# A change to a kernel

A Trainium2 kernel in Tile for eight cores. Each change is traced through the code before it is run; then its result is given, and at the end why.

## The inputs

From the reference program:

~~~python
kernel_name = 'mk_flamingo_gated_d1_seqx_r4_7b8cae'
~~~

The reference program's inputs, by name, type and shape, before any split over the cores:

~~~text
x: bfloat16 [4, 512, 512]
ctx_1024: bfloat16 [4, 512, 256]
g_xattn: bfloat16 [1]
g_ffn: bfloat16 [1]
L0_xattn_Wq: bfloat16 [128, 256]
L0_xattn_bq: bfloat16 [128]
L0_xattn_Wk: bfloat16 [128, 256]
L0_xattn_bk: bfloat16 [128]
L0_ffn_weight: bfloat16 [512, 512]
L0_ffn_gamma: bfloat16 [512]
L0_ffn_beta: bfloat16 [512]
L0_ffn_ln_weight: bfloat16 [512]
L0_ffn_ln_bias: bfloat16 [512]
~~~

## The kernel

This version passes the check below.

~~~python
import concourse.bass as bass
import concourse.tile as tile
from concourse import mybir
from concourse.libnrt import PhysicalAddress
from concourse.masks import make_identity
from concourse.replica_groups import logical_to_physical_core_id
from concourse.kernels.custom_comms.operand import get_peer_info
F32 = mybir.dt.float32
BF = mybir.dt.bfloat16
ACT = mybir.ActivationFunctionType
ALU = mybir.AluOpType
AX = mybir.AxisListType
P = 128
def input_shard_spec():
    return {
        "x": (("core_a", "core_b"), "hbm", None),
        "ctx_1024": (("core_a", "core_b"), None, None),
    }
def kernel(tc, ins, outs):
    nc = tc.nc
    x = ins["x"]
    ctx = ins["ctx_1024"]
    W = ins["L0_ffn_weight"]
    out = outs[0]
    from contextlib import ExitStack
    with ExitStack() as es:
        sb = es.enter_context(tc.sbuf_pool(name="sb", bufs=1))
        ps = es.enter_context(tc.psum_pool(name="ps", bufs=8))
        def pst(dt=F32, shape=None):
            return ps.tile(shape or [P, 512], dt, name="pt", tag="pt")
        ctx_sb = sb.tile([P, 4, 256], BF, name="ctx_sb")
        wq_sb = sb.tile([P, 256], BF, name="wq_sb")
        wk_sb = sb.tile([P, 256], BF, name="wk_sb")
        x_sb = sb.tile([P, 2, 512], BF, name="x_sb")
        w_sb = sb.tile([P, 4, 512], BF, name="w_sb")
        bq_sb = sb.tile([P, 1], BF, name="bq_sb")
        bk_sb = sb.tile([P, 1], BF, name="bk_sb")
        gam = sb.tile([P, 4], BF, name="gam")
        bet = sb.tile([P, 4], BF, name="bet")
        lnw_bc = sb.tile([P, 512], BF, name="lnw_bc")
        lnb_bc = sb.tile([P, 512], BF, name="lnb_bc")
        g2 = sb.tile([P, 2], BF, name="g2")
        nc.sync.dma_start(out=ctx_sb[:], in_=ctx[0].rearrange("(p j) c -> p j c", j=4))
        nc.scalar.dma_start(out=wq_sb[:], in_=ins["L0_xattn_Wq"][:, :])
        nc.scalar.dma_start(out=wk_sb[:], in_=ins["L0_xattn_Wk"][:, :])
        nc.sync.dma_start(out=x_sb[:], in_=x[0].rearrange("(p j) c -> p j c", j=2))
        nc.scalar.dma_start(out=bq_sb[:], in_=ins["L0_xattn_bq"][:].rearrange("(p o) -> p o", o=1))
        nc.scalar.dma_start(out=bk_sb[:], in_=ins["L0_xattn_bk"][:].rearrange("(p o) -> p o", o=1))
        nc.gpsimd.dma_start(out=g2[:, 0:1], in_=ins["g_xattn"][:].partition_broadcast(P))
        nc.gpsimd.dma_start(out=g2[:, 1:2], in_=ins["g_ffn"][:].partition_broadcast(P))
        nc.sync.dma_start(out=w_sb[:], in_=W.rearrange("(p j) k -> p j k", j=4))
        nc.gpsimd.dma_start(out=gam[:], in_=ins["L0_ffn_gamma"][:].rearrange("(p j) -> p j", j=4))
        nc.gpsimd.dma_start(out=bet[:], in_=ins["L0_ffn_beta"][:].rearrange("(p j) -> p j", j=4))
        nc.sync.dma_start(out=lnw_bc[:], in_=ins["L0_ffn_ln_weight"][:].partition_broadcast(P))
        nc.sync.dma_start(out=lnb_bc[:], in_=ins["L0_ffn_ln_bias"][:].partition_broadcast(P))
        ident = sb.tile([P, P], BF, name="ident")
        make_identity(nc, ident[:])
        ones_row = sb.tile([1, P], BF, name="ones_row")
        nc.gpsimd.memset(ones_row[:], 1.0)
        mhalf = sb.tile([P, 2], F32, name="mhalf")
        nc.gpsimd.memset(mhalf[:], -0.5)
        tg = sb.tile([P, 2], F32, name="tg")
        nc.scalar.activation(out=tg[:], in_=g2[:], func=ACT.Tanh)
        wT = sb.tile([P, 4, P], BF, name="wT")
        pw = pst(BF, [P, 4, P])
        for i, w in enumerate((wq_sb, wk_sb)):
            for c in range(2):
                nc.tensor.transpose(pw[:, 2 * i + c, :], w[:, c * P : (c + 1) * P], ident[:])
        nc.vector.tensor_copy(wT[:], pw[:])
        ctxT = sb.tile([P, 2, 4, P], BF, name="ctxT")
        for c in range(2):
            pc = pst(BF, [P, 4, P])
            for j in range(4):
                nc.tensor.transpose(pc[:, j, :], ctx_sb[:, j, c * P : (c + 1) * P], ident[:])
            nc.vector.tensor_copy(ctxT[:, c], pc[:])
        qT = sb.tile([P, 512], BF, name="qT")
        kT = sb.tile([P, 512], BF, name="kT")
        for i, (dst, b) in enumerate(((qT, bq_sb), (kT, bk_sb))):
            pq = pst()
            for c in range(2):
                nc.tensor.matmul(pq[:], lhsT=wT[:, 2 * i + c, :], rhs=ctxT[:, c], start=c == 0, stop=c == 1)
            nc.vector.tensor_scalar(out=dst[:], in0=pq[:], scalar1=b[:, 0:1], scalar2=None, op0=ALU.add)
        p_sb = sb.tile([P, 4, 512], BF, name="p_sb")
        nmax = sb.tile([P, 4], F32, name="nmax")
        ssum = sb.tile([P, 4], F32, name="ssum")
        rsum = sb.tile([P, 4], F32, name="rsum")
        diag = sb.tile([P, 4, P], BF, name="diag")
        for i in range(4):
            pe = pst()
            nc.tensor.matmul(pe[:], lhsT=qT[:, i * P : (i + 1) * P], rhs=kT[:], start=True, stop=True)
            nc.vector.tensor_reduce(out=nmax[:, i : i + 1], in_=pe[:], axis=AX.X, op=ALU.max, negate=True)
            nc.scalar.activation(
                out=p_sb[:, i, :], in_=pe[:], func=ACT.Exp, bias=nmax[:, i : i + 1], accum_out=ssum[:, i : i + 1]
            )
            nc.vector.reciprocal(rsum[:, i : i + 1], ssum[:, i : i + 1])
            nc.vector.tensor_scalar(
                out=diag[:, i, :], in0=ident[:], scalar1=rsum[:, i : i + 1], scalar2=None, op0=ALU.mult
            )
        xc = sb.tile([P, 2, 512], BF, name="xc")
        xs = sb.tile([P, 2, 512], BF, name="xs")
        xsT = sb.tile([P, 4, 2, P], BF, name="xsT")
        st = sb.tile([P, 2, 6], F32, name="st")
        mv = sb.tile([P, 2, 2], F32, name="mv")
        rs = sb.tile([P, 2], F32, name="rs")
        for i in range(2):
            nc.vector.bn_stats(st[:, i], x_sb[:, i])
            nc.vector.bn_aggr(mv[:, i], st[:, i])
        ve = sb.tile([P, 2], F32, name="ve")
        nc.vector.tensor_scalar(out=ve[:], in0=mv[:, :, 1], scalar1=1e-5, scalar2=None, op0=ALU.add)
        nc.gpsimd.tensor_tensor(out=rs[:], in0=ve[:], in1=mhalf[:], op=ALU.pow)
        nc.vector.tensor_scalar(out=rs[:], in0=rs[:], scalar1=tg[:, 0:1], scalar2=None, op0=ALU.mult)
        for i in range(2):
            nc.vector.tensor_scalar(
                out=xc[:, i], in0=x_sb[:, i], scalar1=mv[:, i, 0:1], scalar2=None, op0=ALU.subtract
            )
            nc.vector.tensor_scalar(
                out=xs[:, i],
                in0=x_sb[:, i],
                scalar1=mv[:, i, 0:1],
                scalar2=rs[:, i : i + 1],
                op0=ALU.subtract,
                op1=ALU.mult,
            )
        pxt = pst(BF, [P, 4, 2, P])
        for c in range(4):
            for i in range(2):
                nc.tensor.transpose(pxt[:, c, i, :], xs[:, i].rearrange("l (p j) -> l j p", j=4)[:, c, :], ident[:])
        nc.vector.tensor_copy(xsT[:], pxt[:])
        wmax = sb.tile([P, 1], F32, name="wmax")
        nc.vector.tensor_reduce(
            out=wmax[:], in_=w_sb[:].rearrange("p j k -> p (j k)"), axis=AX.X, op=ALU.max, apply_absolute_value=True
        )
        wmaxb = sb.tile([P, 1], BF, name="wmaxb")
        nc.vector.tensor_copy(wmaxb[:], wmax[:])
        pm = pst(BF, [1, P])
        nc.tensor.transpose(pm[:], wmaxb[:], ident[:])
        wm1 = sb.tile([1, 1], BF, name="wm1")
        nc.vector.tensor_reduce(out=wm1[:], in_=pm[:], axis=AX.X, op=ALU.max)
        pm2 = pst(F32, [P, 1])
        nc.tensor.matmul(pm2[:], lhsT=ones_row[:], rhs=wm1[:], start=True, stop=True)
        sc = sb.tile([P, 1], F32, name="sc")
        nc.vector.tensor_scalar(out=sc[:], in0=pm2[:], scalar1=tg[:, 1:2], scalar2=None, op0=ALU.mult)
        gs = sb.tile([P, 4], F32, name="gs")
        nc.vector.tensor_scalar(out=gs[:], in0=gam[:], scalar1=sc[:, 0:1], scalar2=None, op0=ALU.mult)
        sg = sb.tile([P, 4, 512], BF, name="sg")
        nc.scalar.activation(out=sg[:], in_=w_sb[:], func=ACT.Sign)
        sl = sb.tile([P, 4, 512], BF, name="sl")
        scr = sb.tile([P, 4, 512], BF, name="scr")
        cs = sb.tile([P, 4], F32, name="cs")
        bl = sb.tile([P, 4], F32, name="bl")
        gdiag = sb.tile([P, 4, P], BF, name="gdiag")
        slc = sb.tile([P, 4, 512], BF, name="slc")
        for j in range(4):
            nc.vector.scalar_tensor_tensor(
                out=sl[:, j], in0=sg[:, j], scalar=1.0, in1=lnw_bc[:], op0=ALU.mult, op1=ALU.mult,
                accum_out=cs[:, j : j + 1],
            )
            nc.vector.scalar_tensor_tensor(
                out=scr[:, j], in0=sg[:, j], scalar=1.0, in1=lnb_bc[:], op0=ALU.mult, op1=ALU.mult,
                accum_out=bl[:, j : j + 1],
            )
        nc.vector.tensor_scalar(out=cs[:], in0=cs[:], scalar1=1.0 / 512, scalar2=None, op0=ALU.mult)
        for j in range(4):
            nc.vector.tensor_scalar(
                out=slc[:, j], in0=sl[:, j], scalar1=cs[:, j : j + 1], scalar2=None, op0=ALU.subtract
            )
            nc.gpsimd.tensor_scalar(
                out=gdiag[:, j], in0=ident[:], scalar1=gs[:, j : j + 1],
                scalar2=float((1 + 1e-5) ** -0.5), op0=ALU.mult, op1=ALU.mult,
            )
        wfT = sb.tile([P, 4, 512], BF, name="wfT")
        for c in range(4):
            pf = pst()
            pv = pf[:].rearrange("k (p j) -> k j p", j=4)
            for j in range(4):
                nc.tensor.matmul(
                    pv[:, j, :], lhsT=slc[:, j, c * P : (c + 1) * P], rhs=gdiag[:, j], start=True, stop=True
                )
            nc.scalar.copy(wfT[:, c], pf[:])
        bcol = sb.tile([P, 4], F32, name="bcol")
        bt2 = sb.tile([P, 4], F32, name="bt2")
        bhl = sb.tile([P, 4, 2], BF, name="bhl")
        nc.vector.tensor_tensor(out=bcol[:], in0=bl[:], in1=gs[:], op=ALU.mult)
        nc.vector.tensor_scalar(out=bt2[:], in0=bet[:], scalar1=tg[:, 1:2], scalar2=None, op0=ALU.mult)
        nc.vector.tensor_tensor(out=bcol[:], in0=bcol[:], in1=bt2[:], op=ALU.add)
        nc.vector.tensor_copy(bhl[:, :, 0], bcol[:])
        nc.vector.tensor_tensor(out=bhl[:, :, 1], in0=bcol[:], in1=bhl[:, :, 0], op=ALU.subtract)
        pb = pst(F32, [2, 512])
        for j in range(4):
            nc.tensor.matmul(
                pb[:].rearrange("k (p j) -> k j p", j=4)[:, j, :], lhsT=bhl[:, j], rhs=ident[:], start=True, stop=True
            )
        brow = sb.tile([2, 512], BF, name="brow")
        nc.vector.tensor_copy(brow[:], pb[:])
        ones2 = sb.tile([2, P], BF, name="ones2")
        nc.gpsimd.memset(ones2[:], 1.0)
        pbb = pst()
        nc.tensor.matmul(pbb[:], lhsT=ones2[:], rhs=brow[:], start=True, stop=True)
        bias_bc = sb.tile([P, 512], F32, name="bias_bc")
        nc.scalar.copy(bias_bc[:], pbb[:])
        attT = sb.tile([P, 4, 512], BF, name="attT")
        for c in range(4):
            pa = pst()
            pv = pa[:].rearrange("n (p i) -> n i p", i=4)
            for i in range(4):
                nc.tensor.matmul(
                    pv[:, i, :], lhsT=p_sb[:, i, c * P : (c + 1) * P], rhs=diag[:, i], start=True, stop=True
                )
            if c % 2:
                nc.vector.tensor_copy(attT[:, c], pa[:])
            else:
                nc.scalar.copy(attT[:, c], pa[:])
        x1T = sb.tile([P, 4, 2, P], BF, name="x1T")
        for h in range(2):
            pt = pst(F32, [P, 2, 2, P])
            for cc in range(2):
                c = 2 * h + cc
                for k in range(4):
                    nc.tensor.matmul(
                        pt[:, cc], lhsT=attT[:, k, c * P : (c + 1) * P], rhs=xsT[:, k], start=k == 0, stop=False
                    )
                for i in range(2):
                    nc.tensor.matmul(
                        pt[:, cc, i], lhsT=xc[:, i, c * P : (c + 1) * P], rhs=ident[:], start=False, stop=i == 1
                    )
            if h:
                nc.vector.tensor_copy(x1T[:, 2 * h : 2 * h + 2], pt[:])
            else:
                nc.scalar.copy(x1T[:, 2 * h : 2 * h + 2], pt[:])
        x1b = sb.tile([P, 2, 512], F32, name="x1b")
        st2 = sb.tile([P, 2, 6], F32, name="st2")
        mv2 = sb.tile([P, 2, 2], F32, name="mv2")
        r2 = sb.tile([P, 2], F32, name="r2")
        mine = sb.tile([P, 2, 512], BF, name="mine")
        for i in range(2):
            p1 = pst()
            for k in range(4):
                nc.tensor.matmul(p1[:], lhsT=xsT[:, k, i], rhs=attT[:, k], start=k == 0, stop=False)
            nc.tensor.matmul(p1[:], lhsT=ident[:], rhs=x_sb[:, i], start=False, stop=True)
            nc.vector.bn_stats(st2[:, i], p1[:])
            nc.vector.bn_aggr(mv2[:, i], st2[:, i])
            nc.vector.tensor_scalar(
                out=r2[:, i : i + 1], in0=mv2[:, i, 1:2], scalar1=1e-10 / (1 + 1e-5), scalar2=None, op0=ALU.add
            )
            nc.gpsimd.tensor_tensor(out=r2[:, i : i + 1], in0=r2[:, i : i + 1], in1=mhalf[:, 0:1], op=ALU.pow)
            nc.vector.tensor_tensor(out=x1b[:, i], in0=p1[:], in1=bias_bc[:], op=ALU.add)
        gath = sb.tile([P, 8, 2, 512], BF, name="gath")
        with tc.collective(replica_groups=[list(range(8))], shared_outs=[gath[:]], sems=1) as cc:
            for i in range(2):
                pff = pst()
                for c in range(4):
                    nc.tensor.matmul(pff[:], lhsT=x1T[:, c, i], rhs=wfT[:, c], start=c == 0, stop=c == 3)
                nc.vector.scalar_tensor_tensor(
                    out=mine[:, i], in0=pff[:], scalar=r2[:, i : i + 1], in1=x1b[:, i], op0=ALU.mult, op1=ALU.add
                )
            for arm in tc.SwitchCoreId([mybir.EngineType.Pool, mybir.EngineType.SP], n=128):
                r = arm.logical % 8
                base = arm.logical - r
                pas = [PhysicalAddress.from_phys(logical_to_physical_core_id(base + q)) for q in range(8)]
                if r != 0:
                    info = get_peer_info(arm.pa, pas[0])
                    cc.remote_dma(
                        gath[:, r],
                        mine[:],
                        remote_sem=cc.sems[0],
                        pid=info.peer_pid,
                        routing_id=info.peer_routing_id,
                        dma_engine_mask=info.peer_dma_mask,
                    )
                else:
                    tot = sum(bin(get_peer_info(pas[q], pas[0]).peer_dma_mask).count("1") for q in range(1, 8))
                    cc.wait_entry_barrier(synchronizes=[gath[:]])
                    cc.wait_inc(cc.sems[0], tot, acquire=[gath[:]])
                    ov = out.rearrange("b (h p i) m -> (b h) p i m", h=2, i=2)
                    nc.sync.dma_start(out=ov[0], in_=mine[:])
                    for q in range(1, 8):
                        nc.sync.dma_start(out=ov[q], in_=gath[:, q])
~~~

## The check

Each version is built for the chip and then run in the instruction-level simulator with its race detector on. The run must end, and the outputs must be finite and agree with the reference within bounds. A version can fail by a data race, a semaphore race, a deadlock, NaN or inf, wrong values, a read of memory that it has not written, or a refusal by the build. The simulator fills memory that was never written with NaN and refuses most reads of bytes that still belong to an earlier tile. Tile gives a tile its slot at its first write; tiles of one tag take their slots in the order in which the code first writes them, while other ready work may be reordered; a deadlock over slots is found when the kernel is built.

## Change 1, to the kernel above

~~~diff
--- before.py
+++ after.py
@@ -1,91 +1,151 @@
+from contextlib import ExitStack
 import concourse.bass as bass
-import concourse.tile as tile
 from concourse import mybir
+from concourse.kernels.custom_comms.operand import get_peer_info
 from concourse.libnrt import PhysicalAddress
-from concourse.masks import make_identity
 from concourse.replica_groups import logical_to_physical_core_id
-from concourse.kernels.custom_comms.operand import get_peer_info
 F32 = mybir.dt.float32
 BF = mybir.dt.bfloat16
 ACT = mybir.ActivationFunctionType
 ALU = mybir.AluOpType
 AX = mybir.AxisListType
+ET = mybir.EngineType
 P = 128
+EPS = 1e-5
+SLAB = 520
 def input_shard_spec():
     return {
         "x": (("core_a", "core_b"), "hbm", None),
         "ctx_1024": (("core_a", "core_b"), None, None),
+        "L0_ffn_weight": (("core_b", "hbm"), None),
+        "L0_ffn_gamma": (("core_b", "hbm"),),
     }
+def bits(m):
+    return bin(m).count("1")
+def four(mask, k):
+    assert mask == 0xFFFF
+    return 0xF << (4 * k)
+class Arm:
+    def __init__(self, arm):
+        self.r = arm.logical % 8
+        self.h = self.r % 2
+        base = arm.logical - self.r
+        self.pas = [PhysicalAddress.from_phys(logical_to_physical_core_id(base + q)) for q in range(8)]
+        self.pa = arm.pa
+    def to(self, q):
+        return get_peer_info(self.pa, self.pas[q])
+    def mask(self, src, dst):
+        return get_peer_info(self.pas[src], self.pas[dst]).peer_dma_mask
 def kernel(tc, ins, outs):
     nc = tc.nc
-    x = ins["x"]
-    ctx = ins["ctx_1024"]
-    W = ins["L0_ffn_weight"]
+    x = ins["x"][0]
+    ctx = ins["ctx_1024"][0]
     out = outs[0]
-    from contextlib import ExitStack
     with ExitStack() as es:
         sb = es.enter_context(tc.sbuf_pool(name="sb", bufs=1))
         ps = es.enter_context(tc.psum_pool(name="ps", bufs=8))
-        def pst(dt=F32, shape=None):
+        def pst(shape=None, dt=F32):
             return ps.tile(shape or [P, 512], dt, name="pt", tag="pt")
-        ctx_sb = sb.tile([P, 4, 256], BF, name="ctx_sb")
-        wq_sb = sb.tile([P, 256], BF, name="wq_sb")
-        wk_sb = sb.tile([P, 256], BF, name="wk_sb")
-        x_sb = sb.tile([P, 2, 512], BF, name="x_sb")
-        w_sb = sb.tile([P, 4, 512], BF, name="w_sb")
-        bq_sb = sb.tile([P, 1], BF, name="bq_sb")
-        bk_sb = sb.tile([P, 1], BF, name="bk_sb")
-        gam = sb.tile([P, 4], BF, name="gam")
-        bet = sb.tile([P, 4], BF, name="bet")
-        lnw_bc = sb.tile([P, 512], BF, name="lnw_bc")
-        lnb_bc = sb.tile([P, 512], BF, name="lnb_bc")
-        g2 = sb.tile([P, 2], BF, name="g2")
-        nc.sync.dma_start(out=ctx_sb[:], in_=ctx[0].rearrange("(p j) c -> p j c", j=4))
-        nc.scalar.dma_start(out=wq_sb[:], in_=ins["L0_xattn_Wq"][:, :])
-        nc.scalar.dma_start(out=wk_sb[:], in_=ins["L0_xattn_Wk"][:, :])
-        nc.sync.dma_start(out=x_sb[:], in_=x[0].rearrange("(p j) c -> p j c", j=2))
-        nc.scalar.dma_start(out=bq_sb[:], in_=ins["L0_xattn_bq"][:].rearrange("(p o) -> p o", o=1))
-        nc.scalar.dma_start(out=bk_sb[:], in_=ins["L0_xattn_bk"][:].rearrange("(p o) -> p o", o=1))
+        def t(shape, dt, name):
+            return sb.tile(shape, dt, name=name)
+        ctx_sb = t([P, 4, 256], BF, "ctx_sb")
+        wq_sb = t([P, 256], BF, "wq_sb")
+        wk_sb = t([P, 256], BF, "wk_sb")
+        x_sb = t([P, 2, 512], BF, "x_sb")
+        w_sb = t([P, 512], BF, "w_sb")
+        bq_sb = t([P, 1], BF, "bq_sb")
+        bk_sb = t([P, 1], BF, "bk_sb")
+        gam = t([P, 1], BF, "gam")
+        lnr = t([8, P], BF, "lnr")
+        ber = t([1, 512], BF, "ber")
+        g2 = t([P, 2], BF, "g2")
+        nc.scalar.preload_act_table(ACT.Exp)
+        zero = t([P, 512], BF, "zero")
+        nc.vector.memset(zero[:], 0.0)
+        ident = t([P, P], BF, "ident")
+        nc.gpsimd.memset(ident[:], 0.0)
+        nc.gpsimd.affine_select(
+            out=ident[:], in_=ident[:], compare_op=ALU.not_equal, fill=1.0, base=0,
+            pattern=[[-1, P]], channel_multiplier=1,
+        )
+        nc.gpsimd.dma_start(out=wk_sb[:], in_=ins["L0_xattn_Wk"][:, :])
+        nc.gpsimd.dma_start(out=bk_sb[:], in_=ins["L0_xattn_bk"][:].rearrange("(p o) -> p o", o=1))
+        nc.gpsimd.dma_start(out=bq_sb[:], in_=ins["L0_xattn_bq"][:].rearrange("(p o) -> p o", o=1))
         nc.gpsimd.dma_start(out=g2[:, 0:1], in_=ins["g_xattn"][:].partition_broadcast(P))
         nc.gpsimd.dma_start(out=g2[:, 1:2], in_=ins["g_ffn"][:].partition_broadcast(P))
-        nc.sync.dma_start(out=w_sb[:], in_=W.rearrange("(p j) k -> p j k", j=4))
-        nc.gpsimd.dma_start(out=gam[:], in_=ins["L0_ffn_gamma"][:].rearrange("(p j) -> p j", j=4))
-        nc.gpsimd.dma_start(out=bet[:], in_=ins["L0_ffn_beta"][:].rearrange("(p j) -> p j", j=4))
-        nc.sync.dma_start(out=lnw_bc[:], in_=ins["L0_ffn_ln_weight"][:].partition_broadcast(P))
-        nc.sync.dma_start(out=lnb_bc[:], in_=ins["L0_ffn_ln_bias"][:].partition_broadcast(P))
-        ident = sb.tile([P, P], BF, name="ident")
-        make_identity(nc, ident[:])
-        ones_row = sb.tile([1, P], BF, name="ones_row")
-        nc.gpsimd.memset(ones_row[:], 1.0)
-        mhalf = sb.tile([P, 2], F32, name="mhalf")
-        nc.gpsimd.memset(mhalf[:], -0.5)
-        tg = sb.tile([P, 2], F32, name="tg")
-        nc.scalar.activation(out=tg[:], in_=g2[:], func=ACT.Tanh)
-        wT = sb.tile([P, 4, P], BF, name="wT")
-        pw = pst(BF, [P, 4, P])
-        for i, w in enumerate((wq_sb, wk_sb)):
+        nc.gpsimd.dma_start(out=gam[:], in_=ins["L0_ffn_gamma"][:].rearrange("(p o) -> p o", o=1))
+        for a in tc.SwitchCoreId([ET.SP], n=128):
+            h = Arm(a).h
+            hs = (h, 1 - h)
+            for s in range(2):
+                nc.sync.dma_start(
+                    out=ctx_sb[:, 2 * s : 2 * s + 2],
+                    in_=ctx[hs[s] * 256 : hs[s] * 256 + 256, :].rearrange("(j p) c -> p j c", p=P),
+                )
+            nc.sync.dma_start(out=wq_sb[:], in_=ins["L0_xattn_Wq"][:, :])
+            for s in range(2):
+                nc.sync.dma_start(
+                    out=x_sb[:, :, s * 256 : s * 256 + 256],
+                    in_=x[:, hs[s] * 256 : hs[s] * 256 + 256].rearrange("(i p) c -> p i c", p=P),
+                )
+            nc.sync.dma_start(out=w_sb[:], in_=ins["L0_ffn_weight"][:, :])
+            for k, nm in enumerate(("L0_ffn_ln_weight", "L0_ffn_ln_bias")):
+                for s in range(2):
+                    nc.sync.dma_start(
+                        out=lnr[4 * k + 2 * s : 4 * k + 2 * s + 2, :],
+                        in_=ins[nm][hs[s] * 256 : hs[s] * 256 + 256].rearrange("(c p) -> c p", p=P),
+                    )
+            for s in range(2):
+                nc.sync.dma_start(
+                    out=ber[:, s * 256 : s * 256 + 256],
+                    in_=ins["L0_ffn_beta"][hs[s] * 256 : hs[s] * 256 + 256].rearrange("(o c) -> o c", o=1),
+                )
+        ones_b = t([P, P], BF, "ones_b")
+        nc.vector.memset(ones_b[:], 1.0)
+        mhalf = t([P, 1], F32, "mhalf")
+        nc.vector.memset(mhalf[:], -0.5)
+        warm = pst()
+        for _ in range(5):
+            nc.tensor.matmul(warm[:], lhsT=zero[:, :P], rhs=zero[:], start=True, stop=True)
+        slab = t([P, SLAB], BF, "slab")
+        WT = t([P, 4, SLAB], BF, "WT")
+        aown = [t([P, 4, P], BF, f"aown{i}") for i in range(2)]
+        aoth = [t([P, 4, P], BF, f"aoth{i}") for i in range(2)]
+        mine = [t([P, 512], BF, f"mine{i}") for i in range(2)]
+        gath = [[t([P, 512], BF, f"gath{i}_{q}") for q in range(8)] for i in range(2)]
+        shared = [WT[:], aoth[0][:], aoth[1][:]] + [gath[i][q][:] for i in range(2) for q in range(1, 8)]
+        cc = es.enter_context(tc.collective(replica_groups=[list(range(8))], shared_outs=shared, sems=17))
+        sW, sA, sO = cc.sems[0], cc.sems[1:3], cc.sems[3:]
+        ctxT = t([P, 2, 4, P], BF, "ctxT")
+        for s in range(2):
+            pc = pst([P, 2, 2, P], BF)
             for c in range(2):
-                nc.tensor.transpose(pw[:, 2 * i + c, :], w[:, c * P : (c + 1) * P], ident[:])
-        nc.vector.tensor_copy(wT[:], pw[:])
-        ctxT = sb.tile([P, 2, 4, P], BF, name="ctxT")
+                for j in range(2):
+                    nc.tensor.transpose(pc[:, c, j, :], ctx_sb[:, 2 * s + j, c * P : (c + 1) * P], ident[:])
+            (nc.vector.tensor_copy if s == 0 else nc.scalar.copy)(ctxT[:, :, 2 * s : 2 * s + 2], pc[:])
+        wT = t([P, 4, P], BF, "wT")
+        for i, w in enumerate((wk_sb, wq_sb)):
+            pw = pst([P, 2, P], BF)
+            for c in range(2):
+                nc.tensor.transpose(pw[:, c, :], w[:, c * P : (c + 1) * P], ident[:])
+            (nc.vector.tensor_copy if i == 0 else nc.scalar.copy)(wT[:, 2 * i : 2 * i + 2], pw[:])
+        kT = t([P, 512], BF, "kT")
+        qT = t([P, 256], BF, "qT")
+        pk = pst()
         for c in range(2):
-            pc = pst(BF, [P, 4, P])
-            for j in range(4):
-                nc.tensor.transpose(pc[:, j, :], ctx_sb[:, j, c * P : (c + 1) * P], ident[:])
-            nc.vector.tensor_copy(ctxT[:, c], pc[:])
-        qT = sb.tile([P, 512], BF, name="qT")
-        kT = sb.tile([P, 512], BF, name="kT")
-        for i, (dst, b) in enumerate(((qT, bq_sb), (kT, bk_sb))):
-            pq = pst()
-            for c in range(2):
-                nc.tensor.matmul(pq[:], lhsT=wT[:, 2 * i + c, :], rhs=ctxT[:, c], start=c == 0, stop=c == 1)
-            nc.vector.tensor_scalar(out=dst[:], in0=pq[:], scalar1=b[:, 0:1], scalar2=None, op0=ALU.add)
-        p_sb = sb.tile([P, 4, 512], BF, name="p_sb")
-        nmax = sb.tile([P, 4], F32, name="nmax")
-        ssum = sb.tile([P, 4], F32, name="ssum")
-        rsum = sb.tile([P, 4], F32, name="rsum")
-        diag = sb.tile([P, 4, P], BF, name="diag")
-        for i in range(4):
+            nc.tensor.matmul(pk[:], lhsT=wT[:, c, :], rhs=ctxT[:, c], start=c == 0, stop=c == 1)
+        pq = pst([P, 256])
+        for c in range(2):
+            nc.tensor.matmul(pq[:], lhsT=wT[:, 2 + c, :], rhs=ctxT[:, c, 0:2], start=c == 0, stop=c == 1)
+        nc.vector.tensor_scalar(out=kT[:], in0=pk[:], scalar1=bk_sb[:, 0:1], scalar2=None, op0=ALU.add)
+        nc.scalar.activation(out=qT[:], in_=pq[:], func=ACT.Identity, bias=bq_sb[:, 0:1])
+        p_sb = t([P, 2, 512], BF, "p_sb")
+        nmax = t([P, 2], F32, "nmax")
+        ssum = t([P, 2], F32, "ssum")
+        rsum = t([P, 2], F32, "rsum")
+        diag = t([P, 2, P], BF, "diag")
+        tg = t([P, 2], F32, "tg")
+        for i in range(2):
             pe = pst()
             nc.tensor.matmul(pe[:], lhsT=qT[:, i * P : (i + 1) * P], rhs=kT[:], start=True, stop=True)
             nc.vector.tensor_reduce(out=nmax[:, i : i + 1], in_=pe[:], axis=AX.X, op=ALU.max, negate=True)
@@ -96,182 +156,227 @@
             nc.vector.tensor_scalar(
                 out=diag[:, i, :], in0=ident[:], scalar1=rsum[:, i : i + 1], scalar2=None, op0=ALU.mult
             )
-        xc = sb.tile([P, 2, 512], BF, name="xc")
-        xs = sb.tile([P, 2, 512], BF, name="xs")
-        xsT = sb.tile([P, 4, 2, P], BF, name="xsT")
-        st = sb.tile([P, 2, 6], F32, name="st")
-        mv = sb.tile([P, 2, 2], F32, name="mv")
-        rs = sb.tile([P, 2], F32, name="rs")
+            pa = pst([P, 4, P])
+            for c in range(4):
+                nc.tensor.matmul(
+                    pa[:, c, :], lhsT=p_sb[:, i, c * P : (c + 1) * P], rhs=diag[:, i], start=True, stop=True
+                )
+            (nc.scalar.copy if i == 0 else nc.vector.tensor_copy)(aown[i][:], pa[:])
+        att = aown + aoth
+        nc.scalar.activation(out=tg[:], in_=g2[:], func=ACT.Tanh)
+        xc = t([P, 2, 512], BF, "xc")
+        xs = t([P, 2, 512], BF, "xs")
+        xsT = [t([P, 4, P], BF, f"xsT{i}") for i in range(2)]
+        st = t([P, 2, 6], F32, "st")
+        mv = t([P, 2, 2], F32, "mv")
+        ve = t([P, 2], F32, "ve")
+        rs = t([P, 2], F32, "rs")
         for i in range(2):
             nc.vector.bn_stats(st[:, i], x_sb[:, i])
             nc.vector.bn_aggr(mv[:, i], st[:, i])
-        ve = sb.tile([P, 2], F32, name="ve")
-        nc.vector.tensor_scalar(out=ve[:], in0=mv[:, :, 1], scalar1=1e-5, scalar2=None, op0=ALU.add)
-        nc.gpsimd.tensor_tensor(out=rs[:], in0=ve[:], in1=mhalf[:], op=ALU.pow)
-        nc.vector.tensor_scalar(out=rs[:], in0=rs[:], scalar1=tg[:, 0:1], scalar2=None, op0=ALU.mult)
-        for i in range(2):
+            nc.vector.tensor_scalar(
+                out=ve[:, i : i + 1], in0=mv[:, i, 1:2], scalar1=EPS, scalar2=None, op0=ALU.add
+            )
+            nc.gpsimd.tensor_tensor(out=rs[:, i : i + 1], in0=ve[:, i : i + 1], in1=mhalf[:], op=ALU.pow)
+            nc.vector.tensor_scalar(
+                out=rs[:, i : i + 1], in0=rs[:, i : i + 1], scalar1=tg[:, 0:1], scalar2=None, op0=ALU.mult
+            )
             nc.vector.tensor_scalar(
                 out=xc[:, i], in0=x_sb[:, i], scalar1=mv[:, i, 0:1], scalar2=None, op0=ALU.subtract
             )
             nc.vector.tensor_scalar(
-                out=xs[:, i],
-                in0=x_sb[:, i],
-                scalar1=mv[:, i, 0:1],
-                scalar2=rs[:, i : i + 1],
-                op0=ALU.subtract,
-                op1=ALU.mult,
-            )
-        pxt = pst(BF, [P, 4, 2, P])
+                out=xs[:, i], in0=x_sb[:, i], scalar1=mv[:, i, 0:1], scalar2=rs[:, i : i + 1],
+                op0=ALU.subtract, op1=ALU.mult,
+            )
+            px = pst([P, 4, P], BF)
+            for c in range(4):
+                nc.tensor.transpose(px[:, c, :], xs[:, i, c * P : (c + 1) * P], ident[:])
+            nc.vector.tensor_copy(xsT[i][:], px[:])
+        sg = t([P, 512], BF, "sg")
+        gs = t([P, 1], F32, "gs")
+        gdiag = t([P, P], BF, "gdiag")
+        nc.scalar.activation(out=sg[:], in_=w_sb[:], func=ACT.Sign)
+        nc.gpsimd.tensor_tensor(out=gs[:], in0=gam[:], in1=tg[:, 1:2], op=ALU.mult)
+        nc.gpsimd.tensor_scalar(
+            out=gdiag[:], in0=ident[:], scalar1=gs[:, 0:1], scalar2=1.0, op0=ALU.mult, op1=ALU.mult
+        )
+        wmax = t([P, 1], F32, "wmax")
+        nc.vector.tensor_reduce(out=wmax[:], in_=w_sb[:], axis=AX.X, op=ALU.max, apply_absolute_value=True)
+        nc.vector.memset(slab[:, 512:SLAB], 0.0)
+        nc.vector.tensor_copy(slab[:, 512:513], wmax[:])
+        pf = pst([P, 4, P])
         for c in range(4):
-            for i in range(2):
-                nc.tensor.transpose(pxt[:, c, i, :], xs[:, i].rearrange("l (p j) -> l j p", j=4)[:, c, :], ident[:])
-        nc.vector.tensor_copy(xsT[:], pxt[:])
-        wmax = sb.tile([P, 1], F32, name="wmax")
-        nc.vector.tensor_reduce(
-            out=wmax[:], in_=w_sb[:].rearrange("p j k -> p (j k)"), axis=AX.X, op=ALU.max, apply_absolute_value=True
-        )
-        wmaxb = sb.tile([P, 1], BF, name="wmaxb")
-        nc.vector.tensor_copy(wmaxb[:], wmax[:])
-        pm = pst(BF, [1, P])
-        nc.tensor.transpose(pm[:], wmaxb[:], ident[:])
-        wm1 = sb.tile([1, 1], BF, name="wm1")
-        nc.vector.tensor_reduce(out=wm1[:], in_=pm[:], axis=AX.X, op=ALU.max)
-        pm2 = pst(F32, [P, 1])
-        nc.tensor.matmul(pm2[:], lhsT=ones_row[:], rhs=wm1[:], start=True, stop=True)
-        sc = sb.tile([P, 1], F32, name="sc")
-        nc.vector.tensor_scalar(out=sc[:], in0=pm2[:], scalar1=tg[:, 1:2], scalar2=None, op0=ALU.mult)
-        gs = sb.tile([P, 4], F32, name="gs")
-        nc.vector.tensor_scalar(out=gs[:], in0=gam[:], scalar1=sc[:, 0:1], scalar2=None, op0=ALU.mult)
-        sg = sb.tile([P, 4, 512], BF, name="sg")
-        nc.scalar.activation(out=sg[:], in_=w_sb[:], func=ACT.Sign)
-        sl = sb.tile([P, 4, 512], BF, name="sl")
-        scr = sb.tile([P, 4, 512], BF, name="scr")
-        cs = sb.tile([P, 4], F32, name="cs")
-        bl = sb.tile([P, 4], F32, name="bl")
-        gdiag = sb.tile([P, 4, P], BF, name="gdiag")
-        slc = sb.tile([P, 4, 512], BF, name="slc")
-        for j in range(4):
-            nc.vector.scalar_tensor_tensor(
-                out=sl[:, j], in0=sg[:, j], scalar=1.0, in1=lnw_bc[:], op0=ALU.mult, op1=ALU.mult,
-                accum_out=cs[:, j : j + 1],
-            )
-            nc.vector.scalar_tensor_tensor(
-                out=scr[:, j], in0=sg[:, j], scalar=1.0, in1=lnb_bc[:], op0=ALU.mult, op1=ALU.mult,
-                accum_out=bl[:, j : j + 1],
-            )
-        nc.vector.tensor_scalar(out=cs[:], in0=cs[:], scalar1=1.0 / 512, scalar2=None, op0=ALU.mult)
-        for j in range(4):
-            nc.vector.tensor_scalar(
-                out=slc[:, j], in0=sl[:, j], scalar1=cs[:, j : j + 1], scalar2=None, op0=ALU.subtract
-            )
-            nc.gpsimd.tensor_scalar(
-                out=gdiag[:, j], in0=ident[:], scalar1=gs[:, j : j + 1],
-                scalar2=float((1 + 1e-5) ** -0.5), op0=ALU.mult, op1=ALU.mult,
-            )
-        wfT = sb.tile([P, 4, 512], BF, name="wfT")
-        for c in range(4):
-            pf = pst()
-            pv = pf[:].rearrange("k (p j) -> k j p", j=4)
-            for j in range(4):
-                nc.tensor.matmul(
-                    pv[:, j, :], lhsT=slc[:, j, c * P : (c + 1) * P], rhs=gdiag[:, j], start=True, stop=True
-                )
-            nc.scalar.copy(wfT[:, c], pf[:])
-        bcol = sb.tile([P, 4], F32, name="bcol")
-        bt2 = sb.tile([P, 4], F32, name="bt2")
-        bhl = sb.tile([P, 4, 2], BF, name="bhl")
-        nc.vector.tensor_tensor(out=bcol[:], in0=bl[:], in1=gs[:], op=ALU.mult)
-        nc.vector.tensor_scalar(out=bt2[:], in0=bet[:], scalar1=tg[:, 1:2], scalar2=None, op0=ALU.mult)
-        nc.vector.tensor_tensor(out=bcol[:], in0=bcol[:], in1=bt2[:], op=ALU.add)
-        nc.vector.tensor_copy(bhl[:, :, 0], bcol[:])
-        nc.vector.tensor_tensor(out=bhl[:, :, 1], in0=bcol[:], in1=bhl[:, :, 0], op=ALU.subtract)
-        pb = pst(F32, [2, 512])
-        for j in range(4):
-            nc.tensor.matmul(
-                pb[:].rearrange("k (p j) -> k j p", j=4)[:, j, :], lhsT=bhl[:, j], rhs=ident[:], start=True, stop=True
-            )
-        brow = sb.tile([2, 512], BF, name="brow")
-        nc.vector.tensor_copy(brow[:], pb[:])
-        ones2 = sb.tile([2, P], BF, name="ones2")
-        nc.gpsimd.memset(ones2[:], 1.0)
-        pbb = pst()
-        nc.tensor.matmul(pbb[:], lhsT=ones2[:], rhs=brow[:], start=True, stop=True)
-        bias_bc = sb.tile([P, 512], F32, name="bias_bc")
-        nc.scalar.copy(bias_bc[:], pbb[:])
-        attT = sb.tile([P, 4, 512], BF, name="attT")
-        for c in range(4):
-            pa = pst()
-            pv = pa[:].rearrange("n (p i) -> n i p", i=4)
-            for i in range(4):
-                nc.tensor.matmul(
-                    pv[:, i, :], lhsT=p_sb[:, i, c * P : (c + 1) * P], rhs=diag[:, i], start=True, stop=True
-                )
-            if c % 2:
-                nc.vector.tensor_copy(attT[:, c], pa[:])
-            else:
-                nc.scalar.copy(attT[:, c], pa[:])
-        x1T = sb.tile([P, 4, 2, P], BF, name="x1T")
-        for h in range(2):
-            pt = pst(F32, [P, 2, 2, P])
-            for cc in range(2):
-                c = 2 * h + cc
+            nc.tensor.matmul(pf[:, c, :], lhsT=sg[:, c * P : (c + 1) * P], rhs=gdiag[:], start=True, stop=True)
+        nc.scalar.copy(slab[:, 0:512], pf[:].rearrange("k c o -> k (c o)"))
+        for a in tc.SwitchCoreId([ET.Pool], n=128):
+            m = Arm(a)
+            die = m.r // 4 * 4
+            j = m.r % 4
+            tr = []
+            for k in range(4):
+                q = die + k
+                i = m.to(q)
+                jj = (j + 2 * (q % 2)) % 4
+                dst = lambda ap: bass.Dst(ap, rid=i.peer_routing_id, pnc=i.peer_pid, write_sem=sW.sem)
+                if q % 2 == 0:
+                    pieces = [([slab[:]], [dst(WT[:, jj])])]
+                else:
+                    pieces = [
+                        ([slab[:, 0:256]], [dst(WT[:, jj, 256:512])]),
+                        ([slab[:, 256:512]], [dst(WT[:, jj, 0:256])]),
+                        ([slab[:, 512:SLAB]], [dst(WT[:, jj, 512:SLAB])]),
+                    ]
+                tr.append(bass.RemoteDMATransfer(dma_engine_mask=four(i.peer_dma_mask, k), pieces=pieces))
+            cc.remote_dma_fused(tr)
+        cc.wait_inc(sW, 16, acquire=[WT[:]])
+        for s in range(2):
+            for a in tc.SwitchCoreId([ET.Pool], n=128):
+                m = Arm(a)
+                i = m.to(m.r ^ 1)
+                cc.remote_dma(
+                    aoth[s][:], aown[s][:], remote_sem=sA[s], pid=i.peer_pid, routing_id=i.peer_routing_id,
+                    dma_engine_mask=i.peer_dma_mask,
+                )
+            cc.wait_inc(sA[s], 16, acquire=[aoth[s][:]])
+        pl = pst([P, 8], BF)
+        nc.tensor.transpose(pl[:], lnr[:], ident[0:8, 0:8])
+        lnc = t([P, 8], F32, "lnc")
+        nc.vector.tensor_copy(lnc[:], pl[:])
+        x1T = [t([P, 4, P], BF, f"x1T{i}") for i in range(2)]
+        x1b = [t([P, 512], F32, f"x1b{i}") for i in range(2)]
+        st2 = t([P, 2, 6], F32, "st2")
+        mv2 = t([P, 2, 2], F32, "mv2")
+        r2 = t([P, 2], F32, "r2")
+        dm = t([P, 2], F32, "dm")
+        mdiag = t([P, 2, P], BF, "mdiag")
+        bias_bc = t([P, 512], BF, "bias_bc")
+        csum_bc = t([P, 512], BF, "csum_bc")
+        is2 = t([P, 1], F32, "is2")
+        p1 = [None, None]
+        def nch(c, k):
+            return k if c < 2 else (k + 2) % 4
+        def x1_stage(i):
+            for g in range(2):
+                pt = pst([P, 2, P])
+                for cc_ in range(2):
+                    c = 2 * g + cc_
+                    for k in range(4):
+                        nc.tensor.matmul(pt[:, cc_], lhsT=att[c][:, nch(c, k)], rhs=xsT[i][:, k], start=k == 0, stop=False)
+                    nc.tensor.matmul(
+                        pt[:, cc_], lhsT=xc[:, i, c * P : (c + 1) * P], rhs=ident[:], start=False, stop=True
+                    )
+                nc.vector.tensor_scalar(
+                    out=x1T[i][:, 2 * g], in0=pt[:, 0], scalar1=lnc[:, 2 * g : 2 * g + 1], scalar2=None, op0=ALU.mult
+                )
+                nc.scalar.activation(
+                    out=x1T[i][:, 2 * g + 1], in_=pt[:, 1], func=ACT.Copy, scale=lnc[:, 2 * g + 1 : 2 * g + 2]
+                )
+            pp = pst()
+            p1[i] = pp
+            nc.tensor.matmul(pp[:], lhsT=ident[:], rhs=x_sb[:, i], start=True, stop=False)
+            for c in range(4):
                 for k in range(4):
                     nc.tensor.matmul(
-                        pt[:, cc], lhsT=attT[:, k, c * P : (c + 1) * P], rhs=xsT[:, k], start=k == 0, stop=False
+                        pp[:, c * P : (c + 1) * P], lhsT=xsT[i][:, k], rhs=att[c][:, nch(c, k)], start=False,
+                        stop=c == 3 and k == 3,
                     )
-                for i in range(2):
-                    nc.tensor.matmul(
-                        pt[:, cc, i], lhsT=xc[:, i, c * P : (c + 1) * P], rhs=ident[:], start=False, stop=i == 1
+            nc.vector.bn_stats(st2[:, i], pp[:])
+            nc.vector.bn_aggr(mv2[:, i], st2[:, i])
+            nc.vector.tensor_tensor(out=dm[:, i : i + 1], in0=mv[:, i, 0:1], in1=mv2[:, i, 0:1], op=ALU.subtract)
+            nc.vector.tensor_scalar(
+                out=mdiag[:, i], in0=ident[:], scalar1=dm[:, i : i + 1], scalar2=None, op0=ALU.mult
+            )
+        def const_stage():
+            wm = t([P, 1], BF, "wm")
+            nc.vector.tensor_reduce(out=wm[:], in_=WT[:, :, 512], axis=AX.X, op=ALU.max)
+            pm = pst([1, P], BF)
+            nc.tensor.transpose(pm[:], wm[:], ident[:])
+            wm1 = t([1, 1], BF, "wm1")
+            nc.vector.tensor_reduce(out=wm1[:], in_=pm[:], axis=AX.X, op=ALU.max)
+            pm2 = pst([P, 1])
+            nc.tensor.matmul(pm2[:], lhsT=ones_b[0:1, :], rhs=wm1[:], start=True, stop=True)
+            sc = t([P, 1], F32, "sc")
+            sc2 = t([P, 1], F32, "sc2")
+            nc.vector.tensor_copy(sc[:], pm2[:])
+            nc.vector.tensor_scalar(
+                out=sc2[:], in0=sc[:], scalar1=sc[:, 0:1], scalar2=1.0 / (1 + EPS), op0=ALU.mult, op1=ALU.mult
+            )
+            nc.vector.reciprocal(is2[:], sc2[:])
+            rep = t([P, 8, P], BF, "rep")
+            lns = t([P, 4], F32, "lns")
+            nc.vector.tensor_scalar(out=lns[:], in0=lnc[:, 4:8], scalar1=sc[:, 0:1], scalar2=None, op0=ALU.mult)
+            for c in range(4):
+                nc.gpsimd.tensor_scalar(
+                    out=rep[:, c], in0=ones_b[:], scalar1=lnc[:, c : c + 1], scalar2=1.0, op0=ALU.mult, op1=ALU.mult
+                )
+                nc.gpsimd.tensor_scalar(
+                    out=rep[:, 4 + c], in0=ones_b[:], scalar1=lns[:, c : c + 1], scalar2=1.0,
+                    op0=ALU.mult, op1=ALU.mult,
+                )
+            bet = t([1, 512], BF, "bet")
+            nc.gpsimd.tensor_scalar(
+                out=bet[:], in0=ber[:], scalar1=tg[0:1, 1:2], scalar2=1.0, op0=ALU.mult, op1=ALU.mult
+            )
+            pcs = pst([P, 4, P])
+            for c in range(4):
+                nc.tensor.matmul(pcs[:], lhsT=rep[:, c], rhs=wchunk(c), start=c == 0, stop=c == 3)
+            nc.scalar.copy(csum_bc[:], pcs[:].rearrange("l j o -> l (j o)"))
+            pb = pst([P, 4, P])
+            for c in range(4):
+                nc.tensor.matmul(pb[:], lhsT=rep[:, 4 + c], rhs=wchunk(c), start=c == 0, stop=False)
+            nc.tensor.matmul(
+                pb[:].rearrange("l j o -> l (j o)"), lhsT=ones_b[0:1, :], rhs=bet[:], start=False, stop=True
+            )
+            nc.scalar.copy(bias_bc[:], pb[:].rearrange("l j o -> l (j o)"))
+        def r2_stage(i):
+            nc.vector.tensor_scalar(
+                out=r2[:, i : i + 1], in0=mv2[:, i, 1:2], scalar1=EPS * EPS / (1 + EPS), scalar2=is2[:, 0:1],
+                op0=ALU.add, op1=ALU.mult,
+            )
+            nc.gpsimd.tensor_tensor(out=r2[:, i : i + 1], in0=r2[:, i : i + 1], in1=mhalf[:], op=ALU.pow)
+        def wchunk(c):
+            return WT[:, :, c * P : (c + 1) * P]
+        def ffn_stage(i):
+            pp = p1[i]
+            nc.tensor.matmul(pp[:], lhsT=ident[:], rhs=bias_bc[:], start=False, stop=True, skip_group_check=True)
+            nc.scalar.copy(x1b[i][:], pp[:])
+            pff = pst([P, 4, P])
+            for c in range(4):
+                nc.tensor.matmul(pff[:], lhsT=x1T[i][:, c], rhs=wchunk(c), start=c == 0, stop=False)
+            pf2 = pff[:].rearrange("l j o -> l (j o)")
+            nc.tensor.matmul(pf2, lhsT=mdiag[:, i], rhs=csum_bc[:], start=False, stop=True)
+            nc.vector.scalar_tensor_tensor(
+                out=mine[i][:], in0=pf2, scalar=r2[:, i : i + 1], in1=x1b[i][:], op0=ALU.mult, op1=ALU.add
+            )
+        def send_stage(i):
+            for a in tc.SwitchCoreId([ET.Pool, ET.SP], n=128):
+                m = Arm(a)
+                if m.r:
+                    n = m.to(0)
+                    dst = lambda ap: bass.Dst(
+                        ap, rid=n.peer_routing_id, pnc=n.peer_pid, write_sem=sO[7 * i + m.r - 1].sem
                     )
-            if h:
-                nc.vector.tensor_copy(x1T[:, 2 * h : 2 * h + 2], pt[:])
-            else:
-                nc.scalar.copy(x1T[:, 2 * h : 2 * h + 2], pt[:])
-        x1b = sb.tile([P, 2, 512], F32, name="x1b")
-        st2 = sb.tile([P, 2, 6], F32, name="st2")
-        mv2 = sb.tile([P, 2, 2], F32, name="mv2")
-        r2 = sb.tile([P, 2], F32, name="r2")
-        mine = sb.tile([P, 2, 512], BF, name="mine")
-        for i in range(2):
-            p1 = pst()
-            for k in range(4):
-                nc.tensor.matmul(p1[:], lhsT=xsT[:, k, i], rhs=attT[:, k], start=k == 0, stop=False)
-            nc.tensor.matmul(p1[:], lhsT=ident[:], rhs=x_sb[:, i], start=False, stop=True)
-            nc.vector.bn_stats(st2[:, i], p1[:])
-            nc.vector.bn_aggr(mv2[:, i], st2[:, i])
-            nc.vector.tensor_scalar(
-                out=r2[:, i : i + 1], in0=mv2[:, i, 1:2], scalar1=1e-10 / (1 + 1e-5), scalar2=None, op0=ALU.add
-            )
-            nc.gpsimd.tensor_tensor(out=r2[:, i : i + 1], in0=r2[:, i : i + 1], in1=mhalf[:, 0:1], op=ALU.pow)
-            nc.vector.tensor_tensor(out=x1b[:, i], in0=p1[:], in1=bias_bc[:], op=ALU.add)
-        gath = sb.tile([P, 8, 2, 512], BF, name="gath")
-        with tc.collective(replica_groups=[list(range(8))], shared_outs=[gath[:]], sems=1) as cc:
-            for i in range(2):
-                pff = pst()
-                for c in range(4):
-                    nc.tensor.matmul(pff[:], lhsT=x1T[:, c, i], rhs=wfT[:, c], start=c == 0, stop=c == 3)
-                nc.vector.scalar_tensor_tensor(
-                    out=mine[:, i], in0=pff[:], scalar=r2[:, i : i + 1], in1=x1b[:, i], op0=ALU.mult, op1=ALU.add
-                )
-            for arm in tc.SwitchCoreId([mybir.EngineType.Pool, mybir.EngineType.SP], n=128):
-                r = arm.logical % 8
-                base = arm.logical - r
-                pas = [PhysicalAddress.from_phys(logical_to_physical_core_id(base + q)) for q in range(8)]
-                if r != 0:
-                    info = get_peer_info(arm.pa, pas[0])
-                    cc.remote_dma(
-                        gath[:, r],
-                        mine[:],
-                        remote_sem=cc.sems[0],
-                        pid=info.peer_pid,
-                        routing_id=info.peer_routing_id,
-                        dma_engine_mask=info.peer_dma_mask,
-                    )
+                    g = gath[i][m.r]
+                    if m.h == 0:
+                        pieces = [([mine[i][:]], [dst(g[:])])]
+                    else:
+                        pieces = [
+                            ([mine[i][:, 0:256]], [dst(g[:, 256:512])]),
+                            ([mine[i][:, 256:512]], [dst(g[:, 0:256])]),
+                        ]
+                    cc.remote_dma_fused([bass.RemoteDMATransfer(dma_engine_mask=n.peer_dma_mask, pieces=pieces)])
                 else:
-                    tot = sum(bin(get_peer_info(pas[q], pas[0]).peer_dma_mask).count("1") for q in range(1, 8))
-                    cc.wait_entry_barrier(synchronizes=[gath[:]])
-                    cc.wait_inc(cc.sems[0], tot, acquire=[gath[:]])
-                    ov = out.rearrange("b (h p i) m -> (b h) p i m", h=2, i=2)
-                    nc.sync.dma_start(out=ov[0], in_=mine[:])
+                    ov = out.rearrange("b (h i p) m -> (b h) i p m", h=2, i=2)
+                    nc.sync.dma_start(out=ov[0, i], in_=mine[i][:])
                     for q in range(1, 8):
-                        nc.sync.dma_start(out=ov[q], in_=gath[:, q])
+                        cc.wait_inc(sO[7 * i + q - 1], bits(m.mask(q, 0)), acquire=[gath[i][q][:]])
+                        nc.sync.dma_start(out=ov[q, i], in_=gath[i][q][:])
+        x1_stage(0)
+        const_stage()
+        r2_stage(0)
+        ffn_stage(0)
+        x1_stage(1)
+        r2_stage(1)
+        send_stage(0)
+        ffn_stage(1)
+        send_stage(1)
~~~

### Trace

1. Hunks in order.
   - The shard spec gives each core 128 rows of `L0_ffn_weight` and 128 of `L0_ffn_gamma`. `Arm`, `four` and `bits` are new.
   - Loads: `ctx_sb`, `x_sb`, `lnr` and `ber` arrive in a half order set by `h`. `ident` is built by hand, and `warm` takes a `pt` slot.
   - The collective opens early with 17 semaphores and shares `WT`, `aoth` and `gath`.
   - Attention: each core makes 256 of 512 rows in `aown`. The peer fills `aoth`.
   - Weights: `slab` [128, 520] goes to four cores' `WT`.
   - LayerNorm is refactored (`mdiag`, `csum_bc`, `is2`), and bias is added inside the `p1` bank.
   - Output: `mine[i]` goes to core 0 per half, one semaphore each.

2. Does the shard index match the placement? The old output view `(b h)` makes r = 2b + h, with b over core_a, core_b and h over hbm. Weight shard (core_b, hbm) is therefore r % 4, which is `j`. For r = 6, die = 4 and j = 2, rows 256..383. Both dies hold all four shards, so `die + k` covers the matrix. Consistent.

3. Does the attention exchange respect the rotated order? Core h=1 holds global chunks 2,3,0,1 as local 0,1,2,3. `aown[i]` is [m within chunk, sender's chunk c, n]. On the receiver, local chunk k is the peer's (k + 2) % 4, which is `nch(c, k)` for c >= 2. At c=0, k=3 the index is 3; at c=2, k=0 it is 2; at c=3, k=3 it is 1. `att = aown + aoth` puts peer rows at local columns 2 and 3. Each matches `xsT[i][:, k]`.

4. Weight layout. `pf[:, c, :]` is sign(W) transposed for feature chunk c times gamma and tanh. For destination q=1 and j=3, jj = 5 % 4 = 1, which is global chunk 3 in that core's order. The pieces swap 0:256 with 256:512, so features match local `x1T` chunks, and 512:520 goes separately. For even q the whole 520 columns go. Each `WT[:, jj]` gets one sender and all 520 columns. `slab[:, 512:SLAB]` is zeroed and then column 512 is written, so no unwritten byte is sent.

5. Does `sW` reach exactly 16? A sender uses `0xF << 4k` towards destination k, four engines. Four senders, the core itself included, give 4 x 4 = 16. The open point is whether three pieces of one transfer count once per engine or once per piece; the printed lines do not show it. The Trainium skill's DMA page, "Why a DMA increments its semaphore by 16 and not by 1", describes one final ordered increment per participating engine, which fits a count per transfer. `send_stage` assumes the same with two pieces and `bits(mask)`. The residue stays as doubt.

6. Is the literal 16 on `sA[s]` right? `r ^ 1` lies in the same die, and `four` asserts 0xFFFF for all die pairs, so any build that gets through has 16 bits there. The values of the masks are not printed. `sO` uses a computed count. Indices run from 3 + 0 to 3 + 13 = 16, and `sems=17` holds them. Each semaphore has one wait, so no second wait can be met by its increments.

7. Could the waits lock? Every core issues the W send before waiting on `sW`, A0 before waiting on `sA[0]`, and A1 before waiting on `sA[1]`. No W send depends on remote data: `slab` needs only `w_sb`, `gam`, `tg` and `ident`. Core 0's waits on `sO` depend on peers whose needs from core 0 were sent earlier; its own `r2_stage(1)` is written ahead of `send_stage(0)`. No cycle appears.

8. Core 0 loses `cc.wait_entry_barrier(synchronizes=[gath[:]])`. Is anything on core 0 now unordered? In the old code core 0 sent nothing, so it alone made that call, while the senders used `remote_dma` without one. Now core 0 issues a fused remote DMA and two remote DMAs first. `gath[i][q]` has no local writer before the remote one, and each read follows `acquire=[gath[i][q][:]]` on its own semaphore. `WT` and `aoth` likewise have only remote writers, acquired before `x1_stage(0)`.

9. PSUM. All tiles fit one bank: `pa` and `pff` 4 x 128 x 4 = 2048 bytes. Eight slots serve them; `p1[0]` is held across `const_stage`, whose five tiles are drained in turn. `p1[1]` is allocated after `ffn_stage(0)`. Slot pressure stays low.

10. Does the late bias add survive? `pp` starts over all 512 columns with `ident` and `x_sb`, setting the bits. Later matmuls use start=False. `bn_stats` reads, then `start=False` adds `bias_bc`. The Trainium skill's PSUM page, "The four PSUM rules", says engine reads leave the bits alone and `last_mm` has no effect, so it adds. Nothing else starts in that bank. In `pt`, the second start clears the bits of `pt[:, 0]`, whose group is finished, and its data stays.

11. LayerNorm algebra. `x1T` holds (x1 - mv) x lnw. `dm` = mv - mv2 times csum adds the missing mean term. The scale is `r2` = ((var + EPS²/(1+EPS))/sc2)^-0.5 with sc2 = sc²/(1+EPS), equal to the old sc(1+EPS)^-0.5 factor. Bias is sum lnb x sc x sign x gamma x tanh plus beta x tanh, with no (1+EPS) factor, as before. `bias_bc` is now bf16; outputs already round to bf16 in `mine`.

12. Output. `x_sb` uses `(i p)`, and `ov` uses `(h i p)`; odd senders swap halves to restore global columns. Core 0 has h=0 and needs no swap.

13. Operands. The GpSimd operations touch only SBUF. `qT` uses a bf16 `bq_sb` as ScalarE bias; the Trainium skill's ScalarE table page allows a per-partition SBUF pointer without naming a dtype restriction, which leaves a small build risk. `lnc` is fp32. `ident[0:8, 0:8]` matches `lnr` [8, 128]. The hand-built identity fills 1.0 where p - j = 0. `Copy` with a pointer scale is similar in kind.

14. The chunk maps, counts, barrier order and bank use all agree. The riskiest new access is reading `WT` after sixteen increments from four senders with split pieces, closed by `cc.wait_inc(sW, 16, acquire=[WT[:]])` and the 4 x 4 engine count. The remaining doubt is the piece count and the bf16 bias operand. The forecast is a pass.

Verdict before the run: it passes the check (chance of passing: 76 in 100).

### Result

The version passed the check.

## Why change 1 passed

A near version read memory that it had not written, or went out of bounds:

~~~text
concourse.bass_interp.WorkerFailure: Worker process crashed during simulation: 1 (exit code 1), 2 (exit code 1), 3 (exit code 1), 4 (exit code 1), 5 (exit code 1), 7 (exit code 1), 8 (exit code 1)
Worker 1 raised RuntimeError: Attempt to read data for sbuf tensor is2_2217 (id: 77) accessed memory that's uninitialized
(The other workers' errors are in this exception's `raised`, and on stderr.)
~~~

From that version to this one:

~~~diff
--- before.py
+++ after.py
@@ -254,4 +254,6 @@
         is2 = t([P, 1], F32, "is2")
         p1 = [None, None]
+        def nch(c, k):
+            return k if c < 2 else (k + 2) % 4
         def x1_stage(i):
             for g in range(2):
@@ -260,5 +262,5 @@
                     c = 2 * g + cc_
                     for k in range(4):
-                        nc.tensor.matmul(pt[:, cc_], lhsT=att[c][:, k], rhs=xsT[i][:, k], start=k == 0, stop=False)
+                        nc.tensor.matmul(pt[:, cc_], lhsT=att[c][:, nch(c, k)], rhs=xsT[i][:, k], start=k == 0, stop=False)
                     nc.tensor.matmul(
                         pt[:, cc_], lhsT=xc[:, i, c * P : (c + 1) * P], rhs=ident[:], start=False, stop=True
@@ -276,14 +278,9 @@
                 for k in range(4):
                     nc.tensor.matmul(
-                        pp[:, c * P : (c + 1) * P], lhsT=xsT[i][:, k], rhs=att[c][:, k], start=False,
+                        pp[:, c * P : (c + 1) * P], lhsT=xsT[i][:, k], rhs=att[c][:, nch(c, k)], start=False,
                         stop=c == 3 and k == 3,
                     )
             nc.vector.bn_stats(st2[:, i], pp[:])
             nc.vector.bn_aggr(mv2[:, i], st2[:, i])
-            nc.vector.tensor_scalar(
-                out=r2[:, i : i + 1], in0=mv2[:, i, 1:2], scalar1=EPS * EPS / (1 + EPS), scalar2=is2[:, 0:1],
-                op0=ALU.add, op1=ALU.mult,
-            )
-            nc.gpsimd.tensor_tensor(out=r2[:, i : i + 1], in0=r2[:, i : i + 1], in1=mhalf[:], op=ALU.pow)
             nc.vector.tensor_tensor(out=dm[:, i : i + 1], in0=mv[:, i, 0:1], in1=mv2[:, i, 0:1], op=ALU.subtract)
             nc.vector.tensor_scalar(
@@ -332,4 +329,10 @@
             )
             nc.scalar.copy(bias_bc[:], pb[:].rearrange("l j o -> l (j o)"))
+        def r2_stage(i):
+            nc.vector.tensor_scalar(
+                out=r2[:, i : i + 1], in0=mv2[:, i, 1:2], scalar1=EPS * EPS / (1 + EPS), scalar2=is2[:, 0:1],
+                op0=ALU.add, op1=ALU.mult,
+            )
+            nc.gpsimd.tensor_tensor(out=r2[:, i : i + 1], in0=r2[:, i : i + 1], in1=mhalf[:], op=ALU.pow)
         def wchunk(c):
             return WT[:, :, c * P : (c + 1) * P]
@@ -371,6 +374,8 @@
         x1_stage(0)
         const_stage()
+        r2_stage(0)
         ffn_stage(0)
         x1_stage(1)
+        r2_stage(1)
         send_stage(0)
         ffn_stage(1)
~~~

The easiest place to break was the order in which `is2` is written and read. The only write is `nc.vector.reciprocal(is2[:], sc2[:])` in `const_stage`, and the only read is `scalar2=is2[:, 0:1]` in the `r2` computation.

In the near version that computation sat inside `x1_stage`. The call order was already `x1_stage(0)` and then `const_stage()`, so the first `r2` read `is2` before any instruction had written it. Seven workers crashed, and worker 1's message names the tensor: `sbuf tensor is2_2217` "accessed memory that's uninitialized". Declaring `is2` earlier gave it a name but no bytes.

This version moves the two instructions into `r2_stage` and calls `r2_stage(0)` after `const_stage()`. `r2_stage(1)` comes later still. `mv2` is already filled by `x1_stage`, and `ffn_stage` reads `r2` only afterwards. The deciding rule comes from the code's order and the stated check: a VectorE instruction's read of a tile needs an earlier write of those bytes in the traced program.

The `nch` edits between the two versions concern which key chunk meets which `xsT` chunk. They change no first write, so the message does not bear on them. What the moved `r2` code gives without `nch` is not run.

On a chip. No chip run of this version is shown, and a pass in the simulator leaves that open.

The trace in hindsight. The forecast was right, but no step decided the case: step 11 divided by `sc2` in the algebra without asking who writes its reciprocal `is2` before `r2_stage(0)`.

Step 7 is false in "before waiting on `sW`": `cc.wait_inc` executes nothing by default. It makes later accesses to `WT` or `aoth[s]` wait, and the engine is never held at that line. The absence of a cycle survives this.

Step 9 is false in "whose five tiles": `const_stage` takes four PSUM tiles, `pm`, `pm2`, `pcs` and `pb`. The slot conclusion stands.

Steps 5 and 6 left the per-piece count and the masks open, on unprinted lines. The pass settles in the simulator that the announced counts fit, and that the bf16 bias of step 13 is accepted.

To carry over. When a change factors a scalar such as `is2` out into a stage of its own, list its single write and every read in call order, since the helper functions' definition order and the tile's declaration say nothing about when the bytes are written.
